# Reordering the start-up loads of the chunk phase: activations of chunks 2 to 5, gate bias, router and output weights

A Trainium2 kernel in Tile, reviewed for correctness before it was run.

## The reference

~~~python
import numpy as np
import jax
import jax.numpy as jnp
def _softmax(x, axis=-1):
    return jax.nn.softmax(x, axis=axis)
def _gelu(x):
    return jax.nn.gelu(x, approximate=True)
def _silu(x):
    return jax.nn.silu(x)
def _sigmoid(x):
    return jax.nn.sigmoid(x)
def _layernorm(x, axis=-1, eps=1e-05):
    m = jnp.mean(x, axis=axis, keepdims=True)
    v = jnp.var(x, axis=axis, keepdims=True)
    return (x - m) / jnp.sqrt(v + eps)
def _scatter_add(tgt, idx, src, axis=0):
    return tgt.at[idx].add(src)
def _segment_sum(src, seg, n):
    return jax.ops.segment_sum(src, seg, n)
kernel_name = 'mk_adaln_d1_jaxref_r4_e2a5cf'
def setup_inputs(seed: int=0):
    np.random.seed(seed)
    _w = jnp.asarray
    def _L0_attn_setup():
        import jax, jax.numpy as jnp
        import numpy as np
        D = 256
        H = 16
        DH = 64
        K = 4
        C = H * DH
        def _causal_conv(x, w, b):
            y = jax.lax.conv_general_dilated(x, w, window_strides=(1,), padding=[(K - 1, 0)], feature_group_count=C, dimension_numbers=('NCH', 'OIH', 'NCH'))
            return y + b[None, :, None]
        key = jax.random.key(seed)
        ks = jax.random.split(key, 16)
        s = 0.02
        w = lambda k, shape: jax.random.normal(k, shape, jnp.float32) * s
        return {'hidden_states': jax.random.normal(ks[0], (4, 512, D), jnp.float32), 'Wq': w(ks[1], (C, D)), 'Wk': w(ks[2], (C, D)), 'Wv': w(ks[3], (C, D)), 'Wa': w(ks[4], (H, D)), 'ba': jnp.zeros((H,), jnp.float32), 'Wb': w(ks[5], (H, D)), 'bb': jnp.zeros((H,), jnp.float32), 'conv_q_w': w(ks[6], (C, 1, K)), 'conv_q_b': jnp.zeros((C,), jnp.float32), 'conv_k_w': w(ks[7], (C, 1, K)), 'conv_k_b': jnp.zeros((C,), jnp.float32), 'conv_v_w': w(ks[8], (C, 1, K)), 'conv_v_b': jnp.zeros((C,), jnp.float32), 'Wg': w(ks[9], (C, D)), 'bg': jnp.zeros((C,), jnp.float32), 'Wo': w(ks[10], (D, C))}
    _L0_attn_in = _L0_attn_setup()
    def _L0_ffn_setup():
        import jax, jax.numpy as jnp
        import numpy as np
        S, B, H, F, E, K = (512, 2, 256, 512, 8, 2)
        def _moe_forward(hidden_states, router_w, w1, b1, w2, b2):
            s, b, h = hidden_states.shape
            T = s * b
            x = hidden_states.reshape(T, h)
            logits = jnp.einsum('th,eh->te', x, router_w)
            topk_logits, topk_idx = jax.lax.top_k(logits, K)
            probs = jax.nn.softmax(topk_logits, axis=-1)
            combine = jnp.zeros((T, E), dtype=x.dtype)
            combine = combine.at[jnp.arange(T)[:, None], topk_idx].add(probs.astype(x.dtype))
            hmid = jnp.einsum('th,efh->etf', x, w1) + b1[:, None, :]
            hmid = jax.nn.gelu(hmid, approximate=False)
            y = jnp.einsum('etf,ehf->eth', hmid, w2) + b2[:, None, :]
            out = jnp.einsum('eth,te->th', y, combine)
            return out.reshape(s, b, h)
        key = jax.random.key(seed)
        ks = jax.random.split(key, 6)
        std = 0.02
        return {'hidden_states': jax.random.normal(ks[0], (S, B, H), dtype=jnp.float32), 'router_w': jax.random.normal(ks[1], (E, H), dtype=jnp.float32) * std, 'w1': jax.random.normal(ks[2], (E, F, H), dtype=jnp.float32) * (1.0 / np.sqrt(H)), 'b1': jnp.zeros((E, F), dtype=jnp.float32), 'w2': jax.random.normal(ks[3], (E, H, F), dtype=jnp.float32) * (1.0 / np.sqrt(F)), 'b2': jnp.zeros((E, H), dtype=jnp.float32)}
    _L0_ffn_in = _L0_ffn_setup()
    _L0_c = _w((lambda *s: np.random.randn(*s).astype(np.float32) * 0.05)(4, 256))
    _L0_wmod = _w((lambda *s: np.random.randn(*s).astype(np.float32) * 0.05)(256, 6 * 256) * 256 ** (-0.5))
    _d = {'L0_attn_hidden_states': _L0_attn_in['hidden_states'], 'L0_attn_Wq': _L0_attn_in['Wq'], 'L0_attn_Wk': _L0_attn_in['Wk'], 'L0_attn_Wv': _L0_attn_in['Wv'], 'L0_attn_Wa': _L0_attn_in['Wa'], 'L0_attn_ba': _L0_attn_in['ba'], 'L0_attn_Wb': _L0_attn_in['Wb'], 'L0_attn_bb': _L0_attn_in['bb'], 'L0_attn_conv_q_w': _L0_attn_in['conv_q_w'], 'L0_attn_conv_q_b': _L0_attn_in['conv_q_b'], 'L0_attn_conv_k_w': _L0_attn_in['conv_k_w'], 'L0_attn_conv_k_b': _L0_attn_in['conv_k_b'], 'L0_attn_conv_v_w': _L0_attn_in['conv_v_w'], 'L0_attn_conv_v_b': _L0_attn_in['conv_v_b'], 'L0_attn_Wg': _L0_attn_in['Wg'], 'L0_attn_bg': _L0_attn_in['bg'], 'L0_attn_Wo': _L0_attn_in['Wo'], 'L0_ffn_router_w': _L0_ffn_in['router_w'], 'L0_ffn_w1': _L0_ffn_in['w1'], 'L0_ffn_b1': _L0_ffn_in['b1'], 'L0_ffn_w2': _L0_ffn_in['w2'], 'L0_ffn_b2': _L0_ffn_in['b2'], 'L0_c': _L0_c, 'L0_wmod': _L0_wmod}
    _x0 = _d['L0_attn_hidden_states']
    _d['L0_attn_hidden_states'] = jax.random.normal(jax.random.fold_in(jax.random.key(seed), 1), (4, 1024, 256), dtype=_x0.dtype)
    del _x0
    return _d
def reference(L0_attn_hidden_states, L0_attn_Wq, L0_attn_Wk, L0_attn_Wv, L0_attn_Wa, L0_attn_ba, L0_attn_Wb, L0_attn_bb, L0_attn_conv_q_w, L0_attn_conv_q_b, L0_attn_conv_k_w, L0_attn_conv_k_b, L0_attn_conv_v_w, L0_attn_conv_v_b, L0_attn_Wg, L0_attn_bg, L0_attn_Wo, L0_ffn_router_w, L0_ffn_w1, L0_ffn_b1, L0_ffn_w2, L0_ffn_b2, L0_c, L0_wmod):
    def _L0_attn_ref(hidden_states, Wq, Wk, Wv, Wa, ba, Wb, bb, conv_q_w, conv_q_b, conv_k_w, conv_k_b, conv_v_w, conv_v_b, Wg, bg, Wo):
        import jax, jax.numpy as jnp
        import numpy as np
        D = 256
        H = 16
        DH = 64
        K = 4
        C = H * DH
        def _causal_conv(x, w, b):
            y = jax.lax.conv_general_dilated(x, w, window_strides=(1,), padding=[(K - 1, 0)], feature_group_count=C, dimension_numbers=('NCH', 'OIH', 'NCH'))
            return y + b[None, :, None]
        B, T, _ = hidden_states.shape
        q = jnp.einsum('btd,cd->bct', hidden_states, Wq)
        k = jnp.einsum('btd,cd->bct', hidden_states, Wk)
        v = jnp.einsum('btd,cd->bct', hidden_states, Wv)
        q = jax.nn.silu(_causal_conv(q, conv_q_w, conv_q_b))
        k = jax.nn.silu(_causal_conv(k, conv_k_w, conv_k_b))
        v = jax.nn.silu(_causal_conv(v, conv_v_w, conv_v_b))
        q = q.transpose(0, 2, 1).reshape(B, T, H, DH)
        k = k.transpose(0, 2, 1).reshape(B, T, H, DH)
        v = v.transpose(0, 2, 1).reshape(B, T, H, DH)
        k = k / jnp.maximum(jnp.linalg.norm(k, axis=-1, keepdims=True), 1e-12)
        alpha = jax.nn.sigmoid(jnp.einsum('btd,hd->bth', hidden_states, Wa) + ba)
        beta = jax.nn.sigmoid(jnp.einsum('btd,hd->bth', hidden_states, Wb) + bb)
        def step(S, xs):
            kt, vt, qt, at, bt = xs
            v_old = jnp.einsum('bhij,bhj->bhi', S, kt)
            upd = vt - at[..., None] * v_old
            dS = upd[..., :, None] * kt[..., None, :]
            S = jnp.clip(at[..., None, None] * S + bt[..., None, None] * dS, -5.0, 5.0)
            ot = jnp.einsum('bhij,bhj->bhi', S, qt)
            return (S, ot)
        S0 = jnp.zeros((B, H, DH, DH), hidden_states.dtype)
        xs = (k.transpose(1, 0, 2, 3), v.transpose(1, 0, 2, 3), q.transpose(1, 0, 2, 3), alpha.transpose(1, 0, 2), beta.transpose(1, 0, 2))
        _, ys = jax.lax.scan(step, S0, xs)
        y = ys.transpose(1, 0, 2, 3).reshape(B, T, C)
        g = jax.nn.silu(jnp.einsum('btd,cd->btc', hidden_states, Wg) + bg)
        y = y * g
        out = jnp.einsum('btc,dc->btd', y, Wo)
        return out
    def _L0_ffn_ref(hidden_states, router_w, w1, b1, w2, b2):
        import jax, jax.numpy as jnp
        import numpy as np
        S, B, H, F, E, K = (512, 2, 256, 512, 8, 2)
        def _moe_forward(hidden_states, router_w, w1, b1, w2, b2):
            s, b, h = hidden_states.shape
            T = s * b
            x = hidden_states.reshape(T, h)
            logits = jnp.einsum('th,eh->te', x, router_w)
            topk_logits, topk_idx = jax.lax.top_k(logits, K)
            probs = jax.nn.softmax(topk_logits, axis=-1)
            combine = jnp.zeros((T, E), dtype=x.dtype)
            combine = combine.at[jnp.arange(T)[:, None], topk_idx].add(probs.astype(x.dtype))
            hmid = jnp.einsum('th,efh->etf', x, w1) + b1[:, None, :]
            hmid = jax.nn.gelu(hmid, approximate=False)
            y = jnp.einsum('etf,ehf->eth', hmid, w2) + b2[:, None, :]
            out = jnp.einsum('eth,te->th', y, combine)
            return out.reshape(s, b, h)
        return _moe_forward(hidden_states, router_w, w1, b1, w2, b2)
    x = L0_attn_hidden_states
    mod = (_silu(L0_c) @ L0_wmod).reshape(L0_c.shape[0], 6, 1, -1)
    sa, ca, ga, sb, cb, gb = (mod[:, 0], mod[:, 1], mod[:, 2], mod[:, 3], mod[:, 4], mod[:, 5])
    ga = (2 * (ga >= 0) - 1) * jnp.maximum(jnp.abs(ga), 0.25)
    gb = (2 * (gb >= 0) - 1) * jnp.maximum(jnp.abs(gb), 0.25)
    h = _layernorm(x, axis=-1) * (1 + ca) + sa
    x = x + ga * _L0_attn_ref(h, L0_attn_Wq, L0_attn_Wk, L0_attn_Wv, L0_attn_Wa, L0_attn_ba, L0_attn_Wb, L0_attn_bb, L0_attn_conv_q_w, L0_attn_conv_q_b, L0_attn_conv_k_w, L0_attn_conv_k_b, L0_attn_conv_v_w, L0_attn_conv_v_b, L0_attn_Wg, L0_attn_bg, L0_attn_Wo)
    h = _layernorm(x, axis=-1) * (1 + cb) + sb
    x = x + gb * _L0_ffn_ref(h, L0_ffn_router_w, L0_ffn_w1, L0_ffn_b1, L0_ffn_w2, L0_ffn_b2)
    return x
_drawn_inputs = setup_inputs
def setup_inputs(seed=0):
    import zlib
    import numpy as np
    out = dict(_drawn_inputs(seed))
    spreads = {'L0_attn_ba': (0.0, 0.8),
     'L0_attn_bb': (0.0, 0.8),
     'L0_attn_conv_q_b': (0.0, 0.8),
     'L0_attn_conv_k_b': (0.0, 0.8),
     'L0_attn_conv_v_b': (0.0, 0.8),
     'L0_attn_bg': (0.0, 0.8),
     'L0_ffn_b1': (0.0, 0.66),
     'L0_ffn_b2': (0.0, 0.452)}
    factors = {'L0_attn_Wq': 8.0,
     'L0_attn_Wk': 8.0,
     'L0_attn_Wv': 8.0,
     'L0_attn_Wa': 8.0,
     'L0_attn_Wb': 8.0,
     'L0_attn_conv_q_w': 8.0,
     'L0_attn_conv_k_w': 8.0,
     'L0_attn_conv_v_w': 8.0,
     'L0_attn_Wg': 8.0,
     'L0_attn_Wo': 8.0}
    for name, (base, spread) in spreads.items():
        noise = np.random.default_rng([zlib.crc32(name.encode()), seed]).standard_normal(out[name].shape)
        drawn = base * np.exp(spread * noise) if base else spread * noise
        out[name] = jnp.asarray(drawn.astype(out[name].dtype))
    for name, factor in factors.items():
        out[name] = (out[name] * factor).astype(out[name].dtype)
    return out
~~~

## The kernel before

This version passed the check below.

Parts that the change does not touch are left out, as marked.

~~~python
from contextlib import ExitStack
import concourse.bass as bass
import concourse.tile as tile
from concourse import mybir
from concourse._compat import with_exitstack
F32 = mybir.dt.float32
I32 = mybir.dt.int32
U32 = mybir.dt.uint32
AF = mybir.ActivationFunctionType
ALU = mybir.AluOpType
AX = mybir.AxisListType
PSUM = bass.MemoryType.PSUM
B, D, C, NH, DH, KC = 4, 256, 1024, 16, 64, 4
HP = NH // 2
TC, TH, TE = 32, 16, 8
TP = 2 * TC
BL = 256
NE, NF = 8, 512
P = 128
RW = D + 8
TOK, DIF, FIRST, WHO = D, D + 1, D + 2, D + 4
CLIP = 5.0
SAFE = 4.99
SILU_MIN = -0.28
DOUBTS = 32
LN_EPS = 1e-5
NORM_EPS = 1e-12
GATE_MIN = 0.25
PLAN = "dccckklkblckzldkclkkckkkllknlldvvccvckckccckkkbkkkdccnvkkbccbkvcckdckkkkvccvvcczvbcnckkkccckrvrkrhtttcxrrhtttcvrrcctcchvrzhccvvzcnctsxttchtcvztsbcctrtchctrcrtctvcnnvrzsccscctvtscvscvsvccscttvvtsvc"
_C = {}
# ... lines 31 to 36 left out
C_COLS = _at
C_SHORT = P + NE
def apart(tc, later, earlier):
    tc.declare_no_dep(later.ins, earlier.ins, reason="rows of different tokens or places")
def behind(tc, later, *earlier):
    for one in earlier:
        tc.add_manual_dep(
            later.ins,
            one.ins.name,
            mybir.DependencyInfo(mybir.DependencyClass.Sync, mybir.DependencyReason.DATA),
            reason="rows written there",
        )
def by_batch(outside, rows):
    for h in range(2):
        for b in range(B):
            n, m = (h * B + b) * TH, (b * 2 + h) * TH
            yield outside[n : n + TH], rows[m : m + TH]
def modulation(tc, a, modt, run, modc=None):
    nc = tc.nc
    first = 6 - modt.shape[1]
    CA, GA, CB, GB = 1 - first, 2 - first, 4 - first, 5 - first
    n = P // (B * run)
    with tc.tile_pool(name="m_sb", bufs=1) as mp, tc.tile_pool(
        name="m_ps", bufs=2, space=PSUM
    ) as mps:
        wmod = mp.tile([P, 2, 6 * D], F32, name="wmod")
        nc.scalar.dma_start(wmod, a["wmod"])
        cT = mp.tile([P, 2, B], F32, name="cT")
        nc.sync.dma_start(cT, a["cT"])
        scT = mp.tile([P, 2, B], F32, name="scT")
        nc.scalar.activation(scT, cT, AF.Silu)
        scB = mp.tile([P, 2, n, B, run], F32, name="scB")
# ... lines 69 to 74 left out
        if modc is not None:
            ps = mps.tile([P, 2, 2, B], F32, name="ps_modc")
# ... lines 77 to 88 left out
        for g in range(first // 2, 3):
            ps = mps.tile([P, 512], F32, name="ps_mod")
# ... lines 91 to 101 left out
        for m in (GA, GB):
            sgn = mp.tile([P, D], F32, name=f"sgn{m}")
            nc.vector.tensor_scalar(sgn, modt[:, m], 0.0, 2.0, ALU.is_ge, ALU.mult)
            mag = mp.tile([P, D], F32, name=f"mag{m}")
# ... lines 106 to 111 left out
def layernorm(nc, modt, eps):
    def norm_mod(pool, x, shift, scale, name, eng=None):
        eng = eng or nc.vector
        st = pool.tile([P, 6], F32, name=f"{name}_st")
        nc.vector.bn_stats(st, x)
        mv = pool.tile([P, 2], F32, name=f"{name}_mv")
        nc.vector.bn_aggr(mv, st)
        rs = pool.tile([P, 1], F32, name=f"{name}_rs")
        nc.scalar.activation(rs, mv[:, 1:2], AF.Sqrt, bias=eps)
        nc.vector.reciprocal(rs, rs)
        h = pool.tile([P, D], F32, name=f"{name}_h")
        nc.vector.tensor_scalar(h, x, mv[:, 0:1], rs, ALU.subtract, ALU.mult)
        eng.tensor_tensor(h, h, modt[:, scale], ALU.mult)
        eng.tensor_tensor(h, h, modt[:, shift], ALU.add)
        return h
    return norm_mod
@with_exitstack
def adaln_block(ctx: ExitStack, tc: tile.TileContext, a: dict, out: bass.AP):
    nc = tc.nc
    nch = a["x"].shape[0]
    x1_dram = nc.dram_tensor("x1_scratch", [nch, P, D], F32, kind="Internal").ap()
    cst = ctx.enter_context(tc.tile_pool(name="cst", bufs=1))
    consts = cst.tile([P, C_SHORT], F32, name="consts")
    nc.sync.dma_start(consts, a["consts"][:, :C_SHORT])
    con = {k: consts[:, lo:hi] for k, (lo, hi) in _C.items() if hi <= C_SHORT}
    ones = cst.tile([P, P], F32, name="ones")
    nc.vector.memset(ones, 1.0)
    eps = cst.tile([P, 1], F32, name="eps")
    nc.vector.memset(eps, LN_EPS)
    modt = cst.tile([P, 4, D], F32, name="modt")
    modc = cst.tile([P, 2, 2, B], F32, name="modc")
    norm_mod = layernorm(nc, modt, eps)
    n_safe = cst.tile([1, 3], I32, name="n_safe")
# ... lines 145 to 147 left out
    with tc.tile_pool(name="n_ps", bufs=1, space=PSUM) as pp:
        ps = pp.tile([1, 1], F32, name="ps_ok")
# ... lines 150 to 164 left out
class Routes:
    def __init__(self, nc, pool, nch, con, ones, modt):
        self.room = nch * P + BL
        dram = lambda name, shape: nc.dram_tensor(name, shape, F32, kind="Internal").ap()
# ... lines 169 to 172 left out
        self.spare = pool.tile([1, 1], F32, name="spare_main")
        self.next = pool.tile([P, NE], F32, name="next")
        nc.vector.tensor_scalar(self.next, con["iota8"], float(self.room), None, ALU.mult)
        self.before = pool.tile([P, P], F32, name="before")
        nc.vector.tensor_tensor_scan(self.before, ones, con["ident"], 0.0, ALU.mult, ALU.add)
        nc.vector.tensor_tensor(self.before, self.before, con["ident"], ALU.subtract)
        self.zero = pool.tile([P, RW], F32, name="zero_row")
        nc.gpsimd.memset(self.zero, 0.0)
        nc.gpsimd.memset(self.zero[:, TOK : TOK + 1], float(nch * P))
        toks = pool.tile([P, 4], F32, name="toks")
# ... lines 183 to 188 left out
        self.h = [pool.tile([P, RW], F32, name=f"row_h{i}") for i in range(2)]
# ... lines 190 to 193 left out
        self.of = pool.tile([P, self.nb], F32, name="of_all")
        self.pad = pool.tile([P, 2, self.nb], F32, name="pad_all")
        self.ok = pool.tile([P, 2], F32, name="ok")
        self.nc, self.pool, self.nch, self.iota8 = nc, pool, nch, con["iota8"]
        self.sent = []
        self.peak = pool.tile([P, 2, 1 + nch * TC], F32, name="peak")
# ... lines 200 to 202 left out
        self.free = pool.tile([P, 2, NE], F32, name="free")
        nc.gpsimd.memset(self.free, -1.0)
    def plan(self, room):
        nc, pool, nch, iota8 = self.nc, self.pool, self.nch, self.iota8
        NB = self.nb
        NJ = nch * P // BL
        OVER = 1.0 / BL
# ... lines 210 to 269 left out
        table = pool.tile([1, NB, 2], I32, name="table")
# ... lines 271 to 291 left out
def chunks(ctx, tc, a, nch, con, ones, modt, modc, x1_dram, rt, out):
    nc = tc.nc
    GA, SB, CB, GB = range(4)
    ident, iota8 = con["ident"], con["iota8"]
    npair = nch // 2
    wp = ctx.enter_context(tc.tile_pool(name="c_w", bufs=1))
    bp = ctx.enter_context(tc.tile_pool(name="c_buf", bufs=1))
    s1 = ctx.enter_context(tc.tile_pool(name="c_one", bufs=1))
    s2 = ctx.enter_context(tc.tile_pool(name="c_two", bufs=2))
    s3 = ctx.enter_context(tc.tile_pool(name="c_thr", bufs=3))
    ps_c = ctx.enter_context(tc.tile_pool(name="c_psc", bufs=3, space=PSUM))
    ps_s = ctx.enter_context(tc.tile_pool(name="c_pss", bufs=1, space=PSUM))
    ps_g = ctx.enter_context(tc.tile_pool(name="c_psg", bufs=3, space=PSUM))
    E = mybir.EngineType
    ctx.enter_context(tc.manual_schedule(engines={E.PE, E.DVE, E.Activation, E.Pool}))
    is_open, done = {}, set()
    def take(pool, shape, name, tag=None, bufs=1, **more):
# ... lines 309 to 313 left out
        return pool.tile(shape, F32, name=name, tag=tag, **more)
    def close(*tags):
        for tag in tags:
            is_open[tag] -= 1
            assert is_open[tag] >= 0, tag
    def need(*what):
        assert done.issuperset(what), what
    banks = [0]
    def bank(shape, name):
        banks[0] += 1
        return ps_g.tile(shape, F32, name=name, tag="g")
    half_p = lambda p: slice(p * 64, p * 64 + 64)
    quads = [slice(b * 32, b * 32 + 32) for b in range(B)]
    def weight(name, shape, eng):
        t = wp.tile(list(shape), F32, name=f"w_{name}")
        eng.dma_start(t, a[name])
        return t
    QC, KK, VC = 0, 1, 2
    x_of = {}
    def load_x(c, eng=nc.sync):
        x_of[c] = take(s3, [P, D], "x", bufs=9)
        for there, here in by_batch(a["x"][c], x_of[c]):
            eng.dma_start(here, there)
    def load_kq(hp):
        w = s3.tile([P, 2, 2, P], F32, name="w_kq")
        for x, i in ((KK, 0), (QC, 1)):
            nc.sync.dma_start(w[:, :, i], a["w_qkv"][:, :, x, hp])
        return w
    def load_v(hp):
        w = s3.tile([P, 2, P], F32, name="w_v", bufs=3)
        nc.sync.dma_start(w, a["w_qkv"][:, :, VC, hp])
        wg = s3.tile([P, 2, P], F32, name="w_gt", bufs=4)
        for p in range(2):
            nc.sync.dma_start(wg[:, :, half_p(p)], a["w_g"][:, :, p, hp * DH : (hp + 1) * DH])
        return w, wg
    w_next, v_next = [], []
    wmod = take(s2, [P, 2, 6 * D], "wmod", tag="kq", bufs=2)
    nc.scalar.dma_start(wmod[:, :, : 2 * D], a["wmod"][:, :, : 2 * D])
    few = take(s1, [P, 2 * P + 4 * B], "cond", tag="o", padded_shape=[P, 2 * HP * DH])
    cT, scT = [few[:, x * 2 * B : (x + 1) * 2 * B].rearrange("p (c b) -> p c b", c=2) for x in range(2)]
    scB = few[:, 4 * B :].rearrange("p (c b t) -> p c b t", c=2, b=B)
    nc.sync.dma_start(cT, a["cT"])
    for c, eng in enumerate((nc.sync, nc.scalar)):
        load_x(c, eng)
    conv = weight("conv", (P, 3, HP, KC + 1), nc.scalar)
    nc.scalar.dma_start(wmod[:, :, 2 * D :], a["wmod"][:, :, 2 * D :])
    w_next += [load_kq(0), load_kq(1)]
    w_ab = weight("w_ab", (P, 2, 2 * NH), nc.sync).rearrange("x c (s h p) -> x c s p h", s=2, p=2)
    b_ab = wp.tile([P, 2 * NH], F32, name="w_b_ab")
    nc.sync.dma_start(b_ab, a["b_ab"][0].partition_broadcast(P))
    b_ab = b_ab.rearrange("o (s h p) -> o s p h", s=2, p=2)
    v_next += [load_v(0), load_v(1)]
    rw = weight("router", (P, 2, NE), nc.sync)
    S = bp.tile([P, B, HP, DH], F32, name="S")
    nc.gpsimd.memset(S, 0.0)
    eye = bp.tile([P, TH * (TC + 1) + 1], F32, name="eye")
    nc.gpsimd.memset(eye, 0.0)
    nc.gpsimd.memset(eye[:, 0 :: TC + 1], 1.0)
    diag = lambda z: z.rearrange("p t s -> p (t s)")[:, 0 : TC * TC : TC + 1]
    zero = bp.tile([P, TC], F32, name="zero")
    nc.gpsimd.memset(zero, 0.0)
    root = bp.tile([P, TC], F32, name="root")
    nc.gpsimd.memset(root, -0.5)
    T_all = bp.tile([P, 4, TE * (TC + 1)], F32, name="T")
    nc.gpsimd.memset(T_all, 0.0)
    T = T_all.rearrange("p x y -> p (x y)")[:, : TC * TC].rearrange("p (s t) -> p s t", t=TC)
    T_blocks = T_all[:, :, : TE * TC].rearrange("p x (s t) -> p x s t", t=TC)
    T_diag = T_all.rearrange("p x y -> p (x y)")[:, : TC * TC : TC + 1]
    hT = [bp.tile([P, 2, 2, B, KC - 1 + TC], F32, name=f"hT{i}") for i in range(2)]
    nc.gpsimd.memset(hT[0][:, :, 0, :, : KC - 1], 0.0)
    def statistics(rows):
        n = len(rows)
        mv = take(s1, [P, n, 2], "mv", padded_shape=[P, 8, 2])
        for i, x in enumerate(rows):
            st = s1.tile([P, 6], F32, name="st")
# ... lines 389 to 411 left out
    def routing(chunks, hs):
        for (c, _), line in zip(chunks, hs):
# ... lines 414 to 421 left out
            for dc in range(2):
                nc.tensor.matmul(ps, lhsT=hT2[:, dc], rhs=rw[:, dc], start=(dc == 0), stop=(dc == 1))
            close("wA")
            lg = take(s1, [P, NE], "lg")
            nc.scalar.copy(lg, ps)
            yield
            top = s1.tile([P, NE], F32, name="top")
            idx = s1.tile([P, NE], U32, name="idx")
# ... lines 430 to 447 left out
            few = s1.tile([P, 4 + NE], F32, name="few")
# ... lines 449 to 469 left out
            at = s2.tile([P, 2], U32, name="at")
# ... lines 471 to 519 left out
    class Pair:
# ... lines 521 to 552 left out
        def decays(self):
# ... lines 554 to 586 left out
            twice = s1.tile([P, 2, 32], F32, name="a_twice")
# ... lines 588 to 628 left out
        def values(self):
# ... lines 630 to 632 left out
            for hp in range(HP):
# ... lines 634 to 654 left out
                nc.scalar.activation(
                    gate[:, hp].rearrange("p x b t -> p (x b t)"),
                    ps.rearrange("p y t -> p (y t)"),
                    AF.Silu,
                    bias=b_gt[:, hp : hp + 1],
                )
                yield
# ... lines 662 to 666 left out
        def rows_of_k(self):
# ... lines 668 to 670 left out
            for par in range(2):
                kend.append(take(s3, [P, HP, 2, DH], "kend", bufs=3))
                for x in range(2):
                    need(("kq", self.g))
# ... lines 675 to 697 left out
            k_t = s1.tile([P, 2, TC], F32, name="k_t")
# ... lines 699 to 703 left out
        def triangle(self):
# ... lines 705 to 708 left out
            for par in range(2):
                two = [bank([P, HP, 2, TC], "ps_kk") for _ in range(2)]
                at = banks[0]
                for hp in range(HP):
                    for p in range(2):
                        for b, q in enumerate(quads):
                            nc.tensor.matmul(
                                two[p][q, hp],
                                lhsT=kq[half_p(p), 0, hp, par, b],
                                rhs=kq[half_p(p), :, hp, par, b],
                                start=True,
                                stop=True,
# ... lines 721 to 738 left out
            A = A_all[:, :, : TH * TH].rearrange("p x (t s) -> p x t s", t=TH)
# ... lines 740 to 751 left out
            spread = s2.tile([P, 2, TC], F32, name="spread")
# ... lines 753 to 759 left out
            w_t = s1.tile([P, TC], F32, name="w_t")
            nc.vector.tensor_tensor(w_t, be, rk, ALU.mult)
            close("ab")
            wr = s1.tile([P, TC], F32, name="wr")
# ... lines 764 to 786 left out
            for x in range(2):
# ... lines 788 to 795 left out
                X = take(s1, [P, TE, TE], "X")
# ... lines 797 to 820 left out
            r_r = s1.tile([P, 32], F32, name="r_r")
# ... lines 822 to 831 left out
        def scaled(self):
# ... lines 833 to 841 left out
            for w in (1, 0):
                for par in range(2):
                    sc = take(s1, [P, HP, B, TC], "sc", tag=("kk", "kk_r")[par])
                    for p in range(2):
                        nc.sync.dma_start(
                            sc[half_p(p)].rearrange("q h b t -> q (h b t)"),
                            at_heads(g, w, p, par).partition_broadcast(DH),
                        )
# ... lines 850 to 853 left out
                    if w == 1:
                        last = take(s3, [P, B, HP], "last", bufs=3)
                        nc.gpsimd.tensor_copy(last.rearrange("q b h -> q h b"), sc[:, :, :, TC - 1])
                        self.last.append(last)
# ... lines 858 to 933 left out
    class Chunk:
        def __init__(self, pair, par):
            self.pair, self.par, self.c = pair, par, 2 * pair.g + par
        def passes(self, prev):
# ... lines 938 to 942 left out
            ps_z = [ps_c.tile([P, HP, DH], F32, name="ps_z", tag="c") for _ in range(2)]
            for hp in range(HP):
                for p in range(2):
                    nc.tensor.matmul(
                        ps_z[p][:, hp],
                        lhsT=v[hp // 2][half_p(p), hp % 2, par].rearrange("q b t -> q (b t)"),
                        rhs=ident[half_p(p), half_p(p)],
                        start=(hp == 0),
                        stop=False,
# ... lines 952 to 960 left out
            for hp in range(HP):
                for p in range(2):
                    for b, q in enumerate(quads):
                        nc.tensor.matmul(
                            ps_z[p][q, hp],
                            lhsT=kq[half_p(p), 0, hp, par, b],
                            rhs=S[half_p(p), b, hp],
                            start=False,
                            stop=True,
# ... lines 970 to 980 left out
            for p in range(2):
                ps = ps_c.tile([P, HP, DH], F32, name="ps_u", tag="c")
# ... lines 983 to 997 left out
            ps_o = [ps_c.tile([P, HP, DH], F32, name="ps_o", tag="c") for _ in range(2)]
            for hp in range(HP):
                for p in range(2):
                    for b, q in enumerate(quads):
                        nc.tensor.matmul(
                            ps_o[p][q, hp],
                            lhsT=kq[half_p(p), 1, hp, par, b],
                            rhs=S[half_p(p), b, hp],
                            start=(hp == 0),
                            stop=False,
# ... lines 1008 to 1014 left out
            def state(b2):
                ps = ps_s.tile([P, 2, HP, DH], F32, name="ps_s")
                for hp in range(HP):
                    for i in range(2):
                        for p in range(2):
                            q = quads[2 * b2 + i]
                            nc.tensor.matmul(
                                ps[half_p(p), i, hp],
                                lhsT=kend[q, hp, p],
                                rhs=u[q, hp, p],
# ... lines 1025 to 1088 left out
        def finish(self):
            c, x1 = self.c, self.pair.x[self.par]
            ps_w = bank([P, D], "ps_w")
            for hp in range(HP):
                nc.tensor.matmul(
                    ps_w,
                    lhsT=self.yT[:, hp].rearrange("q b t -> q (b t)"),
                    rhs=w_o[:, hp],
                    start=(hp == 0),
                    stop=(hp == HP - 1),
# ... lines 1099 to 1152 left out
    g_dram = nc.dram_tensor("g_scratch", [npair, 2, 32, B, TC], F32, kind="Internal").ap()
# ... lines 1154 to 1166 left out
    finished = []
    def work(streams, plan):
        for name in plan:
            if name in streams:
                next(streams[name], None)
        for left in streams.values():
            for _ in left:
                pass
    def preparing(pair):
        return dict(
            n=pair.rows(),
            r=pair.routes(),
# ... lines 1179 to 1202 left out
    def loads(first):
        for c in range(first, min(first + 2, nch)):
            load_x(c)
            yield
    def both_of(pair, prev):
# ... lines 1208 to 1216 left out
    def channels_modulation():
# ... lines 1218 to 1230 left out
        nc.vector.tensor_scalar_add(modc[:, :, 1], modc[:, :, 1], 1.0)
    def rows_modulation():
        nc.vector.tensor_copy(scB, scT.unsqueeze(3).to_broadcast([P, 2, B, TC]))
        yield
# ... lines 1235 to 1251 left out
            gate, sgn, mag = modt[:, m], tmp[:, i, 0], tmp[:, i, 1]
            nc.vector.tensor_scalar(sgn, gate, 0.0, 2.0, ALU.is_ge, ALU.mult)
            nc.vector.tensor_scalar(mag, gate, -1.0, None, ALU.mult)
            nc.vector.tensor_tensor(mag, mag, gate, ALU.max)
            yield
            nc.vector.tensor_scalar_max(mag, mag, GATE_MIN)
            nc.vector.scalar_tensor_tensor(gate, sgn, -1.0, mag, op0=ALU.add, op1=ALU.mult)
            yield
        close("yT")
        for there, here in by_batch(rt.tok_at, rt.tok):
            nc.sync.dma_start(here, there)
        for b in range(B):
            nc.sync.dma_start(rt.gates[b : b + 1], modt[b * 32 : b * 32 + 1, GB])
        nc.sync.dma_start(
            rt.rows[NE * rt.room :].rearrange("(s p) d -> p s d", p=P),
            rt.zero.unsqueeze(1).to_broadcast([P, BL // P, RW]),
        )
        yield
    for c in range(2, min(6, nch)):
        load_x(c)
    w_o = wp.tile([P, HP, D], F32, name="w_o")
    b_gt = wp.tile([P, HP], F32, name="b_gt")
    for p in range(2):
        for x in range(2):
            nc.sync.dma_start(
                w_o[half_p(p)].rearrange("q (h x) d -> q x h d", x=2)[:, x],
                a["w_o"][half_p(x), :, p],
            )
        nc.sync.dma_start(b_gt[half_p(p)], a["b_g"][0, p].rearrange("(h i) -> i h", i=DH))
    channels_modulation()
    now_x = [x_of.pop(par) for par in range(2)]
    stat = statistics(now_x)
    hs = [normed(x, stat(i), "ln1_h") for i, x in enumerate(now_x)]
    close("rs", "nm")
    to_channels(0, hs)
    halo(0)
    bias = wp.tile([P, 2, 2, 2, HP], F32, name="bias")
    for par in range(2):
        for s in range(2):
            nc.vector.tensor_copy(bias[:, s, :, par], b_ab[:, s])
    newer = [x_of.pop(2 + par) for par in range(2)] if npair > 1 else None
    now = Pair(0, now_x, newer, [])
    work(dict(b=rows_modulation(), **preparing(now)), PLAN)
    prev = None
    for g in range(npair):
        prev, passes, bounds = both_of(now, prev)
        streams = dict(l=now.below(), c=passes, b=bounds, x=loads(2 * g + 6), z=clears())
        after, finished[:] = list(finished), []
        if g + 1 < npair:
            x = newer
            newer = [x_of.pop(2 * g + 4 + par) for par in range(2)] if g + 2 < npair else None
            now = Pair(g + 1, x, newer, after)
            streams.update(preparing(now))
            work(streams, PLAN)
        else:
            sending = sent(after, nch - 2)
            for i, name in enumerate(name for name in PLAN if name in streams):
                next(streams[name], None)
                if i % 2:
                    next(sending, None)
            work(streams, "")
    bounds = prev.bounds()
    next(bounds)
# ... lines 1315 to 1325 left out
    ext = s1.tile([P, 2], F32, name="ext")
# ... lines 1327 to 1333 left out
def steps(ctx, tc, a, nch, ones, eps, x1_dram):
    nc = tc.nc
    SA, CA, GA = 0, 1, 2
    wp = ctx.enter_context(tc.tile_pool(name="a_w", bufs=1))
    scon = wp.tile([P, C_COLS], F32, name="scon")
    nc.sync.dma_start(scon, a["consts"])
    con = {k: scon[:, lo:hi] for k, (lo, hi) in _C.items()}
    ident, mask, bones, zw = con["ident"], con["mask"], con["bones"], con["zw"]
    modt = wp.tile([P, 6, D], F32, name="modn")
# ... lines 1343 to 1345 left out
    bp = ctx.enter_context(tc.tile_pool(name="a_buf", bufs=1))
    sp = ctx.enter_context(tc.tile_pool(name="a_tmp", bufs=1))
    rp = ctx.enter_context(tc.tile_pool(name="a_ring", bufs=2))
    ps_d = ctx.enter_context(tc.tile_pool(name="a_psd", bufs=2, space=PSUM))
    ps_p = ctx.enter_context(tc.tile_pool(name="a_psp", bufs=2, space=PSUM))
    ps_y = ctx.enter_context(tc.tile_pool(name="a_psy", bufs=1, space=PSUM))
    ps_k = ctx.enter_context(tc.tile_pool(name="a_psk", bufs=1, space=PSUM))
    ps_m = ctx.enter_context(tc.tile_pool(name="a_psm", bufs=2, space=PSUM))
    def weight(name, shape, eng):
        t = wp.tile(list(shape), F32, name=f"w_{name}")
        eng.dma_start(t, a[name])
        return t
    x_sb = [bp.tile([P, D], F32, name=f"x_sb{i}") for i in range(1)]
    w_ab = weight("w_ab", (P, 2, 2 * NH), nc.sync)
    w_bv = weight("w_bv", (P, 2, 2, HP), nc.sync)
    b_ab = weight("b_ab", (1, 2 * NH), nc.sync)
    b_bv = weight("b_bv", (1, 2, HP), nc.sync)
    conv = weight("conv", (P, 3, HP, KC + 1), nc.sync)
    selh = weight("selh", (NH, HP, P), nc.sync)
    w_qkv = weight("w_qkv", (P, 2, 3, HP, P), nc.scalar)
    w_g = weight("w_g", (P, 2, 2, HP * DH), nc.sync)
    b_g = weight("b_g", (1, 2, HP * DH), nc.sync)
    w_o = weight("w_o", (P, HP // 2, 2, D), nc.scalar)
    S = [bp.tile([P, HP, DH], F32, name=f"S{b}") for b in range(B)]
    aS = [bp.tile([P, HP, DH], F32, name=f"aS{b}") for b in range(B)]
    ext = bp.tile([P, 3, HP, B, KC - 1 + TC], F32, name="ext")
    kq = [bp.tile([P, TH + half, P], F32, name=f"kq{half}") for half in range(2)]
    kz = [bp.tile([P, TH, P], F32, name=f"kz{half}") for half in range(2)]
    abc = [bp.tile([P, HP, B, TC], F32, name=f"abc{i}") for i in range(1)]
    v2 = [bp.tile([P, 2, HP, DH], F32, name=f"v2_{i}") for i in range(1)]
    hT = [bp.tile([P, 2, 2, B * TH], F32, name=f"hT{i}") for i in range(1)]
# ... lines 1377 to 1382 left out
    def pre(i):
        h = norm_mod(sp, x_sb[i], SA, CA, "ln1")
        ps_h = ps_m.tile([P, 2, 2, B, TH], F32, name="ps_h", tag="m")
# ... lines 1386 to 1389 left out
        hbt = sp.tile([P, 2, B, TC], F32, name="hbt")
# ... lines 1391 to 1394 left out
        ps_s = ps_m.tile([P, 2 * NH], F32, name="ps_s", tag="m")
# ... lines 1396 to 1398 left out
        ab = sp.tile([P, 2, NH], F32, name="ab")
        nc.scalar.activation(ab.rearrange("p s h -> p (s h)"), ps_s, AF.Sigmoid)
        ps_v = ps_m.tile([P, 2, HP], F32, name="ps_bv", tag="m")
# ... lines 1402 to 1409 left out
        beta_r = sp.tile([P, 2, HP], F32, name="beta_r")
        nc.scalar.activation(beta_r, ps_v, AF.Sigmoid)
        nc.vector.tensor_copy(ext[:, :, :, :, : KC - 1], ext[:, :, :, :, TC:])
        act = sp.tile([P, 3, HP, B, TC], F32, name="act")
        for hp in range(HP):
            ps_q = ps_m.tile([P, 3, B, TC], F32, name="ps_q", tag="m")
# ... lines 1416 to 1441 left out
        vn = sp.tile([P, HP, 2, B, TH], F32, name="vn")
# ... lines 1443 to 1446 left out
        k2 = sp.tile([P, HP, B * TC], F32, name="k2", tag="k2")
# ... lines 1448 to 1450 left out
        ps_n = ps_m.tile([P, HP, 2], F32, name="ps_n", tag="m")
        for hp in range(HP):
            nc.tensor.matmul(ps_n[:, hp], lhsT=k2[:, hp], rhs=bones, start=True, stop=True)
        scl = sp.tile([P, 3, NH], F32, name="scl")
        nrm = sp.tile([P, NH], F32, name="nrm")
# ... lines 1456 to 1463 left out
        ps_t = ps_m.tile([NH, 3, P], F32, name="ps_t", tag="m")
        for s in range(3):
            nc.tensor.transpose(ps_t[:, s], scl[:, s], ident)
        sclT = sp.tile([NH, 3, P], F32, name="sclT")
        nc.scalar.copy(sclT, ps_t)
        ks = sp.tile([P, HP, B, TC], F32, name="ks", tag="k2")
        kn = sp.tile([P, HP, B, TC], F32, name="kn")
        for hp in range(HP):
            ps_b = ps_m.tile([P, 3, P], F32, name="ps_b", tag="m")
# ... lines 1473 to 1504 left out
        for half in range(2):
            ps_r = ps_m.tile([P, HP, DH], F32, name="ps_r", tag="m")
# ... lines 1507 to 1519 left out
    def gate_out(i, half, y):
        ps_g = ps_k.tile([P, HP * DH], F32, name="ps_g", tag="k")
        for p in range(2):
            o = ps_g[p * 64 : (p + 1) * 64]
            nc.tensor.matmul(o, lhsT=ones[:, :64], rhs=b_g[:, p], start=True, stop=False)
            for dc in range(2):
                nc.tensor.matmul(
# ... lines 1527 to 1532 left out
        g = sp.tile([P, HP * DH], F32, name="g")
        nc.scalar.activation(g, ps_g, AF.Silu)
        yg = sp.tile([P, HP * DH], F32, name="yg")
        nc.vector.tensor_tensor(yg, y, g, ALU.mult)
        ps_c = ps_k.tile([P, HP // 2, 2, 64], F32, name="ps_c", tag="k")
# ... lines 1538 to 1542 left out
    def post(i, x1_to, ygT):
        ps_o = ps_m.tile([P, D], F32, name="ps_o", tag="m")
        for h4 in range(HP // 2):
            for p in range(2):
                nc.tensor.matmul(
                    ps_o,
                    lhsT=ygT[:, h4, p].rearrange("p h n -> p (h n)"),
                    rhs=w_o[:, h4, p],
                    start=(h4 == 0 and p == 0),
                    stop=(h4 == HP // 2 - 1 and p == 1),
                )
        x1 = sp.tile([P, D], F32, name="x1")
        nc.vector.tensor_tensor(x1, ps_o, modt[:, GA], ALU.mult)
        nc.vector.tensor_tensor(x1, x1, x_sb[i], ALU.add)
        for there, here in by_batch(
            x1, x1_dram[bass.ds(x1_to, 1)].rearrange("c n d -> (c n) d")
        ):
            nc.sync.dma_start(here, there)
    def scan(i):
        ygT = sp.tile([P, HP // 2, 2, 2, 64], F32, name="ygT")
        y = None
        for s in range(TC + 1):
# ... lines 1565 to 1567 left out
            if s % 4 == 0 and not last:
                kdT = ps_k.tile([P, 4, P], F32, name="kdT", tag="k")
                for x in range(4):
                    nc.tensor.transpose(kdT[:, x], kz[half][:, t + x], ident)
                kd = rp.tile([P, 4, P], F32, name="kd", bufs=3)
                nc.scalar.copy(kd, kdT)
            pp = [ps_p.tile([P, HP * DH], F32, name="pp") for _ in range(2)]
            u = rp.tile([P, HP * DH], F32, name="u")
# ... lines 1576 to 1603 left out
            if not last:
                for b in range(B):
                    dd = ps_d.tile([P, HP, DH], F32, name="dd")
# ... lines 1607 to 1615 left out
            if s > 0:
                ty = (s - 1) % TH
                if ty == 0:
                    y = ps_y.tile([P, HP * DH], F32, name="y")
# ... lines 1620 to 1635 left out
class Doubts:
    def __init__(self, nc, pool, psum, nch, rt):
        self.nc, self.pool, self.psum, self.nch, self.rt = nc, pool, psum, nch, rt
    def parts(self):
        nc, nch, rt, peak = self.nc, self.nch, self.rt, self.rt.peak
        ok = rt.ok[:, 0:1]
        K = DOUBTS
        names = iter(range(100))
        new = lambda p, *shape, dtype=F32: self.pool.tile(
# ... lines 1645 to 1658 left out
        ps = self.psum.tile([P, D], F32, name="ps_yb")
# ... lines 1660 to 1676 left out
        nc.vector.tensor_tensor_scan(iota, step[:, :K], iota, 0.0, ALU.mult, ALU.add)
        here = new(P, K, nch)
        both(
            here,
            iota.unsqueeze(2).to_broadcast([P, K, nch]),
            rank.unsqueeze(1).to_broadcast([P, K, nch]),
# ... lines 1683 to 1691 left out
        lists = new(P, 2, K)
        both(part, here, from_c.unsqueeze(1).to_broadcast([P, K, nch]), ALU.mult)
        reduce(lists[:, 0], part, AX.X, ALU.add)
        yield
# ... lines 1696 to 1700 left out
        )
        both(part, here, start.unsqueeze(1).to_broadcast([P, K, nch]), ALU.mult)
        reduce(lists[:, 1], part, AX.X, ALU.add)
        yield
        ps = self.psum.tile([P, D], F32, name="ps_yb")
# ... lines 1706 to 1715 left out
        W = 2 * TC
# ... lines 1717 to 1721 left out
        ] + [(z, rt.g_dram[x].rearrange("p (c t) -> (p c) t", t=TC)) for x, z in enumerate(a_k)]
        for o, there in pieces:
            m = o.shape[1] // 2
            for w in range(2):
                nc.gpsimd.indirect_dma_start(
                    out=o[:, w * m : (w + 1) * m],
                    out_offset=None,
                    in_=there,
                    in_offset=bass.IndirectOffsetOnAxis(ap=at[:, w : w + 1], axis=0),
                )
# ... lines 1732 to 1768 left out
def block_of(ctx, tc, a, nch, con, rt, out, side):
    nc = tc.nc
    ident = con["ident"]
    NS = BL // P
    table = rt.table
    kp = ctx.enter_context(tc.tile_pool(name="b_keep", side=side, bufs=1))
    sp = ctx.enter_context(tc.tile_pool(name="b_sb", side=side, bufs=2))
    wp = ctx.enter_context(tc.tile_pool(name="b_w", side=side, bufs=4))
    ps_t = ctx.enter_context(tc.tile_pool(name="b_pst", bufs=2, space=PSUM))
    ps_h = ctx.enter_context(tc.tile_pool(name="b_psh", bufs=4, space=PSUM))
    ps_y = ctx.enter_context(tc.tile_pool(name="b_psy", bufs=2, space=PSUM))
    places = out.rearrange("c p d -> (c p) d")
    gates = kp.tile([P, B, D], F32, name="gates")
    for b in range(B):
        nc.sync.dma_start(gates[:, b], rt.gates[b].partition_broadcast(P))
    SP = [mybir.EngineType.SP]
    class Block:
        def __init__(self, i):
            self.i = i
        def load(self):
# ... lines 1789 to 1791 left out
            self.hb = wp.tile([P, NS, RW], F32, name="hb")
# ... lines 1793 to 1797 left out
            self.w1 = wp.tile([P, 2, NF], F32, name="w1")
            nc.sync.dma_start(self.w1, a["w1"][bass.ds(e, 1)].rearrange("o p c f -> (o p) c f"))
            self.w2 = wp.tile([P, 4, D], F32, name="w2")
            nc.sync.dma_start(self.w2, a["w2"][bass.ds(e, 1)].rearrange("o p c f -> (o p) c f"))
            self.b1 = wp.tile([P, 4], F32, name="b1")
            nc.sync.dma_start(self.b1, a["b1"][:, bass.ds(e, 1)].rearrange("p o c -> p (o c)"))
            self.b2 = wp.tile([P, D], F32, name="b2")
# ... lines 1805 to 1807 left out
        def turn(self):
            ps = ps_t.tile([P, 2, NS, P], F32, name="ps_t")
# ... lines 1810 to 1812 left out
            self.hT = sp.tile([P, 2, BL], F32, name="hT")
# ... lines 1814 to 1816 left out
        def places(self):
            hb, i = self.hb, self.i
            tanh = sp.tile([P, NS], F32, name="tanh")
            nc.scalar.activation(tanh, hb[:, :, DIF], AF.Tanh, scale=0.5)
            to = sp.tile([P, NS], F32, name="to")
# ... lines 1822 to 1824 left out
            self.at = sp.tile([P, NS], U32, name="at_b", bufs=4)
            nc.vector.tensor_tensor(self.at, to, hb[:, :, TOK], ALU.add)
            prob = sp.tile([P, NS], F32, name="prob")
# ... lines 1828 to 1831 left out
            self.share = sp.tile([P, NS, B], F32, name="share")
# ... lines 1833 to 1840 left out
        def opened(self):
            self.gate = sp.tile([P, NS, D], F32, name="gate")
# ... lines 1843 to 1850 left out
        def middle(self):
            self.hm = sp.tile([P, 4, BL], F32, name="hm")
            for fc in range(4):
                ps = ps_h.tile([P, BL], F32, name="ps_hm")
# ... lines 1855 to 1863 left out
            self.yb = sp.tile([P, NS, D], F32, name="yb", bufs=3)
        def result(self, s):
            ps = ps_y.tile([P, D], F32, name="ps_yb")
# ... lines 1867 to 1884 left out
def blocks(ctx, tc, a, nch, con, rt, out):
    nc = tc.nc
    NS, NB = BL // P, rt.main
    Block, ps_y = block_of(ctx, tc, a, nch, con, rt, out, "right")
    doubts = Doubts(nc, ctx.enter_context(tc.tile_pool(name="b_doubts", bufs=1)), ps_y, nch, rt)
    E = mybir.EngineType
# ... lines 1891 to 1900 left out
    for i, one in enumerate(todo):
# ... lines 1902 to 1908 left out
        one.gated(0)
        now = []
        for s in range(NS):
            now.append(one.result(s))
            behind(tc, now[-1], *put)
            if s == 0:
                one.gated(1)
        if i + 1 < NB:
            apart(tc, now[1], now[0])
            todo[i + 1].places()
        put = now
        next(checks, None)
    for _ in checks:
        pass
@with_exitstack
def rest(ctx, tc, a, nch, con, rt, out):
    Block, _ = block_of(ctx, tc, a, nch, con, rt, out, "right")
    put = []
    for i in range(rt.main, rt.nb):
# ... lines 1928 to 1932 left out
        one.opened()
        now = []
        for s in range(BL // P):
            one.gated(s)
            now.append(one.result(s))
            behind(tc, now[-1], *put)
        apart(tc, now[1], now[0])
        put = now
@with_exitstack
def experts(ctx, tc, a, nch, con, norm_mod, modt, x1_dram, out):
    nc = tc.nc
    SB, CB, GB = 1, 2, 3
    ident, iota8 = con["ident"], con["iota8"]
    nsub = min(4, nch)
    wp = ctx.enter_context(tc.tile_pool(name="e_w", bufs=1))
    sp = ctx.enter_context(tc.tile_pool(name="e_sb", bufs=2))
    ps_h = ctx.enter_context(tc.tile_pool(name="e_psh", bufs=3, space=PSUM))
    ps_y = ctx.enter_context(tc.tile_pool(name="e_psy", bufs=3, space=PSUM))
    ps_m = ctx.enter_context(tc.tile_pool(name="e_psm", bufs=2, space=PSUM))
    rw = wp.tile([P, 2, NE], F32, name="rw")
    nc.sync.dma_start(rw, a["router"])
    b1 = wp.tile([P, NE, 4], F32, name="b1")
    nc.sync.dma_start(b1, a["b1"])
    b2 = wp.tile([NE, D], F32, name="b2")
    nc.sync.dma_start(b2, a["b2"])
    w1, w2 = [], []
    for e in range(NE):
        w1.append(wp.tile([P, 2, NF], F32, name=f"w1_{e}"))
        nc.scalar.dma_start(w1[e], a["w1"][e])
        w2.append(wp.tile([P, 4, D], F32, name=f"w2_{e}"))
        nc.scalar.dma_start(w2[e], a["w2"][e])
    for g in range(nch // nsub):
        x1 = sp.tile([P, nsub, D], F32, name="x1e", bufs=3)
        nc.sync.dma_start(x1, x1_dram[g * nsub : (g + 1) * nsub].rearrange("c p d -> p c d"))
        h2T = sp.tile([P, 2, nsub, P], F32, name="h2T")
        comb = sp.tile([P, nsub, NE], F32, name="comb")
        combT = sp.tile([NE, nsub, P], F32, name="combT")
        acc = sp.tile([P, nsub, D], F32, name="acc")
        for c in range(nsub):
            h = norm_mod(sp, x1[:, c], SB, CB, "ln2")
            ps_t = ps_m.tile([P, 2, P], F32, name="ps_t2", tag="m")
# ... lines 1974 to 1976 left out
            ps_l = ps_m.tile([P, NE], F32, name="ps_l", tag="m")
            for dc in range(2):
                nc.tensor.matmul(
                    ps_l, lhsT=h2T[:, dc, c], rhs=rw[:, dc], start=(dc == 0), stop=(dc == 1)
                )
            lg = sp.tile([P, NE], F32, name="lg")
            nc.vector.tensor_copy(lg, ps_l)
            top = sp.tile([P, NE], F32, name="top")
            idx = sp.tile([P, NE], U32, name="idx")
            nc.vector.max_with_indices(top, idx, lg)
            idf = sp.tile([P, 2], F32, name="idf")
            nc.vector.tensor_copy(idf, idx[:, 0:2])
            dif = sp.tile([P, 2], F32, name="dif")
            nc.vector.tensor_tensor(dif[:, 0:1], top[:, 0:1], top[:, 1:2], ALU.subtract)
            nc.vector.tensor_tensor(dif[:, 1:2], top[:, 1:2], top[:, 0:1], ALU.subtract)
            prob = sp.tile([P, 2], F32, name="prob")
            nc.scalar.activation(prob, dif, AF.Sigmoid)
            one = sp.tile([P, 2, NE], F32, name="one")
# ... lines 1995 to 2000 left out
            ps_ct = ps_m.tile([NE, P], F32, name="ps_ct", tag="m")
            nc.tensor.transpose(ps_ct, comb[:, c], ident)
            nc.vector.tensor_copy(combT[:, c], ps_ct)
            ps_b = ps_m.tile([P, D], F32, name="ps_b2", tag="m")
            nc.tensor.matmul(ps_b, lhsT=combT[:, c], rhs=b2, start=True, stop=True)
            nc.vector.tensor_copy(acc[:, c], ps_b)
        for e in range(NE):
            hm = sp.tile([P, 4, nsub, P], F32, name="hm")
            for fc in range(4):
                ps = ps_h.tile([P, nsub * P], F32, name="ps_hm")
# ... lines 2011 to 2021 left out
            for c in range(nsub):
                ps = ps_y.tile([P, D], F32, name="ps_ye")
# ... lines 2024 to 2033 left out
        for c in range(nsub):
            for there, here in by_batch(out[g * nsub + c], x1[:, c]):
                nc.sync.dma_start(there, here)
def _constants():
    import numpy as np
# ... lines 2039 to 2060 left out
def _layout(i):
# ... lines 2062 to 2090 left out
    )
    r["b_g"] = g("L0_attn_bg").reshape(1, HP, 2, DH).transpose(0, 2, 1, 3).reshape(1, 2, -1)
    r["w_o"] = (
        g("L0_attn_Wo").T.reshape(HP // 2, 2, 2, DH, D).transpose(1, 3, 0, 2, 4)
        .reshape(P, HP // 2, 2, D)
    )
    r["router"] = rows(g("L0_ffn_router_w").T)
    r["w1"] = g("L0_ffn_w1").transpose(0, 2, 1).reshape(NE, 2, P, NF).transpose(0, 2, 1, 3)
    r["w2"] = g("L0_ffn_w2").transpose(0, 2, 1).reshape(NE, 4, P, D).transpose(0, 2, 1, 3)
    r["b1"] = g("L0_ffn_b1").reshape(NE, 4, P).transpose(2, 0, 1)
    r["b2"] = g("L0_ffn_b2")
    return {k: np.ascontiguousarray(v) for k, v in r.items()}
def kernel(**inputs):
    import concourse.bacc as _bacc
# ... lines 2105 to 2107 left out
    aps = {
        k: nc.dram_tensor(f"in_{k}", v.shape, mybir.dt.from_np(v.dtype), kind="ExternalInput").ap()
        for k, v in arrays.items()
    }
    nch = arrays["x"].shape[0]
    out = nc.dram_tensor("out_0", (nch, P, D), F32, kind="ExternalOutput").ap()
    with tile.TileContext(nc) as tc:
        adaln_block(tc, aps, out)
    r = _run(nc, [{f"in_{k}": v for k, v in arrays.items()}], core_ids=[0])
    got = r.results[0]["out_0"]
    return got.reshape(nch, 2, B, TH, D).transpose(2, 0, 1, 3, 4).reshape(B, nch * TC, D)
~~~

## The change

The start of the chunk phase queues many DMAs on the sync queue before the first pair can be prepared. The change keeps only what the first pair needs up front and moves the gate bias ahead of the value weights. The x tiles of chunks 2 to 5, the router weights and the output projection are allocated at once, but their DMAs are issued from a generator, `later_loads`. That generator is interleaved with the first pair's preparation as stream `c` of `PLAN`, so the early critical path gets the DMA engines sooner.

~~~diff
--- before.py
+++ after.py
@@ -331,9 +331,11 @@
     QC, KK, VC = 0, 1, 2
     x_of = {}
     def load_x(c, eng=nc.sync):
         x_of[c] = take(s3, [P, D], "x", bufs=9)
-        for there, here in by_batch(a["x"][c], x_of[c]):
+        fill_x(c, x_of[c], eng)
+    def fill_x(c, x, eng):
+        for there, here in by_batch(a["x"][c], x):
             eng.dma_start(here, there)
     def load_kq(hp):
         w = s3.tile([P, 2, 2, P], F32, name="w_kq")
         for x, i in ((KK, 0), (QC, 1)):
@@ -361,10 +363,13 @@
     w_ab = weight("w_ab", (P, 2, 2 * NH), nc.sync).rearrange("x c (s h p) -> x c s p h", s=2, p=2)
     b_ab = wp.tile([P, 2 * NH], F32, name="w_b_ab")
     nc.sync.dma_start(b_ab, a["b_ab"][0].partition_broadcast(P))
     b_ab = b_ab.rearrange("o (s h p) -> o s p h", s=2, p=2)
+    b_gt = wp.tile([P, HP], F32, name="b_gt")
+    for p in range(2):
+        nc.sync.dma_start(b_gt[half_p(p)], a["b_g"][0, p].rearrange("(h i) -> i h", i=DH))
     v_next += [load_v(0), load_v(1)]
-    rw = weight("router", (P, 2, NE), nc.sync)
+    rw = wp.tile([P, 2, NE], F32, name="w_router")
     S = bp.tile([P, B, HP, DH], F32, name="S")
     nc.gpsimd.memset(S, 0.0)
     eye = bp.tile([P, TH * (TC + 1) + 1], F32, name="eye")
     nc.gpsimd.memset(eye, 0.0)
@@ -1266,19 +1271,24 @@
             rt.rows[NE * rt.room :].rearrange("(s p) d -> p s d", p=P),
             rt.zero.unsqueeze(1).to_broadcast([P, BL // P, RW]),
         )
         yield
+    w_o = wp.tile([P, HP, D], F32, name="w_o")
     for c in range(2, min(6, nch)):
-        load_x(c)
-    w_o = wp.tile([P, HP, D], F32, name="w_o")
-    b_gt = wp.tile([P, HP], F32, name="b_gt")
-    for p in range(2):
-        for x in range(2):
-            nc.sync.dma_start(
-                w_o[half_p(p)].rearrange("q (h x) d -> q x h d", x=2)[:, x],
-                a["w_o"][half_p(x), :, p],
-            )
-        nc.sync.dma_start(b_gt[half_p(p)], a["b_g"][0, p].rearrange("(h i) -> i h", i=DH))
+        x_of[c] = take(s3, [P, D], "x", bufs=9)
+    def later_loads():
+        for c, x in list(x_of.items())[2:]:
+            fill_x(c, x, nc.sync)
+            yield
+        nc.sync.dma_start(rw, a["router"])
+        for p in range(2):
+            for x in range(2):
+                nc.sync.dma_start(
+                    w_o[half_p(p)].rearrange("q (h x) d -> q x h d", x=2)[:, x],
+                    a["w_o"][half_p(x), :, p],
+                )
+        yield
+    late = later_loads()
     channels_modulation()
     now_x = [x_of.pop(par) for par in range(2)]
     stat = statistics(now_x)
     hs = [normed(x, stat(i), "ln1_h") for i, x in enumerate(now_x)]
@@ -1290,9 +1300,9 @@
         for s in range(2):
             nc.vector.tensor_copy(bias[:, s, :, par], b_ab[:, s])
     newer = [x_of.pop(2 + par) for par in range(2)] if npair > 1 else None
     now = Pair(0, now_x, newer, [])
-    work(dict(b=rows_modulation(), **preparing(now)), PLAN)
+    work(dict(b=rows_modulation(), c=late, **preparing(now)), PLAN)
     prev = None
     for g in range(npair):
         prev, passes, bounds = both_of(now, prev)
         streams = dict(l=now.below(), c=passes, b=bounds, x=loads(2 * g + 6), z=clears())
~~~

## The check

The check is the build for the chip, then a run in the instruction-level simulator with its race detector on. The run must end, and the outputs must be finite and agree with the reference within bounds. The ways it can end:

A. it passes
B. a data race: two accesses to the same memory (SBUF, PSUM or DRAM) that nothing orders, a PSUM bank conflict among them
C. a semaphore race: a wait that different increments can meet, or an increment or clear that is not ordered with a wait and can change what the wait sees
D. deadlock or hang: instructions wait on each other for ever, whether the build finds the cycle, the simulator stops, or the run times out
E. NaN or inf turns up in an output or on the way
F. wrong values: finite, but they differ from the reference by more than the check allows
G. a read of memory that was never written or still holds another tile's data, or an access out of bounds
H. the build refuses the kernel: no space, an operand or instruction that the hardware rules do not allow, or a check of the builder such as low-precision accumulation
I. the chip stops the program with an error

## The review, before the run

**x tiles of chunks 2 to 5 (highest risk).** The input has T = 1024 and TC = 32, so nch = 32 and npair = 16. The new loop `for c in range(2, min(6, nch))` only does `x_of[c] = take(...)`. The single place that can fill these tiles is `for c, x in list(x_of.items())[2:]: fill_x(c, x, nc.sync)`.

`later_loads` contains `yield`, so `late = later_loads()` runs none of its body. The slice is evaluated at the first `next`, which happens inside `work(dict(b=rows_modulation(), c=late, **preparing(now)), PLAN)`, at the second symbol of `PLAN` ("dc…").

The contents of `x_of` up to that point are:
- After the `take` loop: {0, 1, 2, 3, 4, 5}.
- After `now_x = [x_of.pop(par) for par in range(2)]`: {2, 3, 4, 5}.
- After `newer = [x_of.pop(2 + par) ...]`: {4, 5}.
- At the first `next(late)`: the list has two items and `[2:]` is empty.

The `[2:]` is right only for the dictionary as it stood when `late` was created. When it runs, `fill_x` is called zero times. Tiles 2 and 3 live on in `newer`. Tiles 4 and 5 stay in `x_of` and are popped at g = 0 by `x_of.pop(2 * g + 4 + par)`. Nothing later repairs them, because `loads(2 * g + 6)` starts at chunk 6.

**Who reads them.** `Pair(0, now_x, newer, [])` receives tiles 2 and 3, and at g = 0 `Pair(g + 1, x, newer, after)` takes them as its own rows. Layernorm statistics and normalisation must read x before `finish` uses `self.pair.x[self.par]`. No DMA or engine write precedes that first read, so no dependency or semaphore exists to wait on.

The tag has `bufs=9` and only chunks 0 and 1 have been written, so these slots are fresh. The simulator's fill for unwritten memory is NaN. Either a check on the unwritten tile stops first, or NaN goes through the statistics into hT, q/k/v and the state S. Tile assigns a slot at the first write, so the build could also object to a read with no earlier write. The cause is the same in each case.

**Router weights `rw`.** The tile is now filled in `later_loads`. With the empty list, the first `next(late)` issues this DMA immediately. `routing` works on finished chunks, and there are none in the first `work`. Safe.

**`w_o`.** Four DMAs (p, x) cover both partition halves and both x positions, as before. They are issued on that same first `next`. The reader in `finish` belongs to the later passes, and `work` drains every stream before returning. Safe.

**`b_gt`.** The two DMAs cover partitions 0–63 and 64–127 and now come earlier. The reader `bias=b_gt[:, hp : hp + 1]` comes later in program order. Safe.

**Stream key `c`.** The main loop already builds `dict(l=..., c=passes, ...)` and then calls `streams.update(preparing(now))`. So `preparing` cannot own `c` without losing the passes, and there is no duplicate keyword. Surplus `c` symbols are absorbed by `next(..., None)`.

**Space and slot counts.** There are still six `x` takes before the first pair and two per trip, against 9 slots. `w_o`, `b_gt` and `rw` keep their shapes and their pool. There is no new SBUF or PSUM pressure.

**PSUM, races, semaphores.** No matmul, bank or manual dependency changes. The moved DMAs write tiles whose readers Tile tracks.

**Numerics.** No arithmetic changes.

The place that deserves the least trust is `list(x_of.items())[2:]` inside a lazily started generator. Loading of chunks 2 to 5 is lost entirely.

Chances: A 2%, B 1%, C 1%, D 6%, E 18%, F 2%, G 61%, H 8%, I 1%.

Forecast: G

## The result

The version read memory that it had not written, or went out of bounds.

~~~text
RuntimeError: Attempt to read data for sbuf tensor x_189 (id: 47) accessed memory that's uninitialized
~~~

## The repair

A later version passed the same check. Against the failing version:

~~~diff
--- before.py
+++ after.py
@@ -1269,20 +1269,21 @@
             nc.sync.dma_start(rt.gates[b : b + 1], modt[b * 32 : b * 32 + 1, GB])
         nc.sync.dma_start(
             rt.rows[NE * rt.room :].rearrange("(s p) d -> p s d", p=P),
             rt.zero.unsqueeze(1).to_broadcast([P, BL // P, RW]),
         )
         yield
     w_o = wp.tile([P, HP, D], F32, name="w_o")
     for c in range(2, min(6, nch)):
         x_of[c] = take(s3, [P, D], "x", bufs=9)
+    unread = list(x_of.items())[2:]
     def later_loads():
-        for c, x in list(x_of.items())[2:]:
+        for c, x in unread:
             fill_x(c, x, nc.sync)
             yield
         nc.sync.dma_start(rw, a["router"])
         for p in range(2):
             for x in range(2):
                 nc.sync.dma_start(
                     w_o[half_p(p)].rearrange("q (h x) d -> q x h d", x=2)[:, x],
                     a["w_o"][half_p(x), :, p],
                 )
~~~

## Why

**The fault.** In the failing version the x tiles of chunks 2 to 5 are allocated, but no DMA ever fills them. The loop `for c in range(2, min(6, nch))` now only does `x_of[c] = take(s3, [P, D], "x", bufs=9)`. The only code left to fill them is `for c, x in list(x_of.items())[2:]:`, inside `later_loads`.

`later_loads` contains `yield`, so it is a generator. `late = later_loads()` runs none of its body. The slice is evaluated at the first `next`, and that comes from `work(dict(b=rows_modulation(), c=late, **preparing(now)), PLAN)`.

`x_of` is a dict that is changed in between. The input length is 1024 and `TC` is 32, so `nch` is 32 and `npair` is 16. The keys in order are:

- After the `take` loop: 0, 1, 2, 3, 4, 5.
- After `now_x = [x_of.pop(par) for par in range(2)]`: 2, 3, 4, 5.
- After `newer = [x_of.pop(2 + par) for par in range(2)] if npair > 1 else None`: 4, 5.
- At the first `next(late)`, reached at the second symbol of `PLAN` ("dccc…"): 4, 5, so `[2:]` is empty.

The loop body therefore never runs. The first `next` goes straight to `nc.sync.dma_start(rw, a["router"])` and the `w_o` loads.

Nothing else supplies the data. Tiles 2 and 3 are handed over in `newer`. Tiles 4 and 5 are popped in trip g = 0 by `x_of.pop(2 * g + 4 + par)`. The later stream `loads(2 * g + 6)` starts at chunk 6. The first instruction that reads one of the four tiles finds memory that nothing has written, and the simulator stops with "accessed memory that's uninitialized" on a tensor named `x_189`. The tile name passed to `take` is `"x"`, which fits.

**The repair.** Two lines matter: `unread = list(x_of.items())[2:]`, placed directly after the `take` loop, and `for c, x in unread:`. The slice is now taken while the keys are 0 to 5, so `unread` holds chunks 2, 3, 4 and 5 and keeps the tile objects whatever is popped later.

The generator then does real work. The first four `c` symbols of `PLAN` stand at positions 2, 3, 4 and 11. They issue the fills of chunks 2, 3, 4 and 5 in that order. The fifth `c`, at position 17, issues `rw` and `w_o`.

This cures the fault rather than silencing the check, because the tiles receive their input rows. The later version passed the same check, values included. The repair has no other changed line. The move of `b_gt`, the delayed `rw` and `w_o`, and the use of stream key `c` stayed as they were in the version that passed, so none of them fails the check by itself.

**Not settled.** The message does not say which of chunks 2 to 5 `x_189` is, nor which instruction read it. The bodies of `Pair.rows` and `normed` are left out, so it cannot be told whether the read came in the first `work` call or later. Nor is it shown how a tile that was not yet written when it was read came by an address; the failure shown is the uninitialised read.

## On a chip

Yes, it can do harm: no instruction of the chunk phase loads the rows of chunks 2 to 5, so there they would be computed from whatever bytes those SBUF slots held, and the recurrent state `S` would carry the error into later chunks. This rests on the code alone; no chip run is shown.

## The review in hindsight

The review was right in both cause and letter. The deciding step was to ask when the slice is evaluated instead of reading it where it is written: "`later_loads` contains `yield`, so `late = later_loads()` runs none of its body." It then listed the keys of `x_of` after each `pop` and reached "At the first `next(late)`: the list has two items and `[2:]` is empty."

It also closed the other way out by checking that `loads(2 * g + 6)` starts at chunk 6. It left open whether NaN, a build refusal or the check on unwritten memory would come first, and gave the last the largest share. The result agrees.

## What to carry to other kernels

When loads are moved into a Python generator, evaluate each expression in its body at the `next` that reaches it, the first `next` at the earliest, not at the line that creates the generator. If it reads a dict or list that other code pops from, write out the contents at that moment. For every tile whose allocation is split from its fill, find the DMA that is really emitted for it and place it before the first reader. A slice that is correct where it is written can be empty where it runs, and the kernel then simply emits fewer DMAs.
